# A change to a kernel

A Trainium2 kernel in raw Bass. Each change is traced through the code before it is run; then its result is given, and at the end why.

## The inputs

From the reference program:

~~~python
kernel_name = 'mk_hybrid_d1_jaxref_r8_59cd37'
~~~

The reference program's inputs, by name, type and shape:

~~~text
L0_attn_a_resid: float32 [16, 256, 128]
L0_attn_a_norm_w: float32 [128]
L0_attn_a_skip_w: float32 [256, 128]
L0_attn_a_in_w: float32 [256, 128]
L0_attn_a_conv_w: float32 [256, 1, 4]
L0_attn_a_conv_b: float32 [256]
L0_attn_a_wd1: float32 [64, 256]
L0_attn_a_wd2: float32 [256, 64]
L0_attn_a_wd2_b: float32 [256]
L0_attn_a_wb: float32 [16, 256]
L0_attn_a_wc: float32 [16, 256]
L0_attn_a_A_log: float32 [256, 16]
L0_attn_a_W_D: float32 [256]
L0_attn_a_out_w: float32 [128, 256]
L0_attn_b_W: float32 [400, 128]
L0_ffn_wqkv: float32 [2, 128, 1536]
L0_ffn_q_scale: float32 [2, 64]
L0_ffn_k_scale: float32 [2, 64]
L0_ffn_wo: float32 [2, 512, 128]
L0_ffn_ln_g: float32 [2, 128]
L0_ffn_ln_b: float32 [2, 128]
L0_ffn_w1: float32 [2, 128, 682]
L0_ffn_b1: float32 [2, 682]
L0_ffn_w2: float32 [2, 341, 128]
L0_ffn_b2: float32 [2, 128]
~~~

## The kernel

This version passes the check below. Parts that the changes do not touch are left out, as marked.

~~~python
from contextlib import ExitStack
import concourse.bass as bass
from concourse import mybir
P = 128
F32 = mybir.dt.float32
BF16 = mybir.dt.bfloat16
ALU = mybir.AluOpType
ACT = mybir.ActivationFunctionType
AX = mybir.AxisListType
NSEQ, L, D = 16, 256, 128
T = L // P
E, NS, DD, CONV = 256, 16, 64, 4
EC = E // P
GN = 2
NG = NS // GN
H, DH, W = 8, 64, 64
INNER = H * DH
HID = int(D * 4 * 2 / 3)
HC = (HID + P - 1) // P
HR = [min(P, HID - c * P) for c in range(HC)]
PH, PS = 16, 8
PG = PH // 4
LN_EPS = 1e-5
AHEAD = 2
LN_PARTS = 2
LN_PART = NSEQ // LN_PARTS
CALLS = 2
class Stream:
    def __init__(self, sem, steps):
        self.sem, self.steps = sem, steps
        self.index = {s: n for n, s in enumerate(steps)}
        assert len(self.index) == len(steps)
        self.at = 0
        self.credit = AHEAD * len(steps)
    def __call__(self, i, step):
        return (i + (AHEAD - 1)) * len(self.steps) + (self.index[step] + 1)
    def all(self, i):
        return (i + AHEAD) * len(self.steps)
    def done(self, step):
        assert self.steps[self.at % len(self.steps)] == step, (self.steps[self.at % len(self.steps)], step)
        self.at += 1
        return self.sem, 1
class Stages:
    def __init__(self, new_sem, name, order, stages):
        self.order = order.split()
        self.stage = {s: n for n, st in enumerate(stages) for s in st.split()}
        self.streams = [Stream(new_sem(f"{name}_{n}"), mine) if mine else None for n, mine in
                        enumerate([[s for s in self.order if self.stage[s] == n] for n in range(len(stages))])]
    def at(self, i, step):
        stream = self.streams[self.stage[step]]
        return stream.sem, stream(i, step)
    def done(self, step):
        return self.streams[self.stage[step]].done(step)
def run_windows(eng, stages, step, count):
    n = 1 + max(stages.stage.values())
    def window(k, parity, live):
        for s in stages.order:
            lag = stages.stage[s]
            if lag in live:
                step(s, k - lag, (parity - lag) % 2)
# ... lines 61 to 68 left out
F_STAGES = [
    "zc xT hT qk0 v0 sq0 ve0 v1 ve1 ss0 cl0 rn0 kn0 qa0 qb0 qs0 qk1 sq1 ss1 cl1 rn1 kn1 qa1 qb1 qs1 T00 "
    "Te00 T01 Te01 T10 Te10 T11 Te11",
    "s00 nm00 p00 pT000 pe000 o00 rs00 on00 s01 nm01 p01 pT010 pe010 o01 rs01 on01 s10 nm10 p10 pT100 "
    "pe100 pT101 pe101 o10 rs10 on10 s11 nm11 p11 pT110 pe110 pT111 pe111 o11 rs11 on11",
    "oT0 oe0 oT1 oe1 wo z1 sh hb st mv vv rv zb hn hnT he w1a g0 w1b g1 u1 w1c u0 w2 z2"]
F_ORDER = {
    "dve": "zc hT nm00 z1 ss0 cl0 nm01 rs00 st mv kn0 nm10 qa0 hn on00 ss1 cl1 nm11 pe101 rs01 on01 qs0 kn1 qa1 "
        "u1 rs10 on10 pe111 qs1 u0 rs11 on11 z2",
    "pe": "oT0 xT s00 oT1 qk0 wo pT000 v0 s01 sh o00 v1 s10 pT010 qk1 pT100 s11 pT101 hnT o01 w1a pT110 o10 w1b "
        "pT111 T00 w1c T01 o11 T10 w2 T11",
    "act": "oe0 oe1 p00 sq0 ve0 pe000 hb p01 pe010 p10 sq1 ve1 pe100 he p11 g0 pe110 g1 Te00 Te01 Te10 Te11",
    "pool": "rn0 vv rv qb0 rn1 qb1 zb"}
P_STAGES = [
    "zc xT xTe g abs min exp ln lg cum hg hi r1 mid mid2 lo hgT he v vc q0 qc0 q1 qc1 k0 kc0 k1 kc1",
    "bc00 e00 s00 ab00 u00 m00 rm00 p00 pT00 pe00 o00 bc01 e01 s01 ab01 u01 m01 rm01 p01 pT01 pe01 o01 "
    "bc02 e02 s02 ab02 u02 m02 rm02 p02 pT02 pe02 o02 bc03 e03 s03 ab03 u03 m03 rm03 p03 pT03 pe03 o03 "
    "bc10 e10 s10 ab10 u10 m10 rm10 p10 pT10 pe10 o10 bc11 e11 s11 ab11 u11 m11 rm11 p11 pT11 pe11 o11 "
    "bc12 e12 s12 ab12 u12 m12 rm12 p12 pT12 pe12 o12 bc13 e13 s13 ab13 u13 m13 rm13 p13 pT13 pe13 o13 "
    "ot0",
    "ot1 OT0 rn0 y0 OT1 rn1 y1 x"]
P_ORDER = {
    "dve": "ot1 zc u00 m00 rn0 rm00 y0 u01 m01 rn1 y1 u02 m02 rm01 pe00 min u03 rm02 pe01 m03 lg cum rm03 hg hi "
        "u10 pe02 m10 he rm10 u11 vc r1 pe03 m11 rm11 u12 m12 ot0 pe10 u13 rm12 pe11 m13 mid mid2 rm13 pe12 kc0 pe13 "
        "lo kc1",
    "pe": "bc00 s00 OT0 bc01 s01 OT1 bc02 s02 xT bc03 g s03 bc10 pT00 s10 o00 pT01 s11 o01 pT02 hgT bc11 s12 pT03 v "
        "bc12 s13 o02 o03 pT10 bc13 q0 pT11 o10 q1 pT12 o11 k0 pT13 o12 k1 o13",
    "act": "e00 ab00 e01 ab01 e02 xTe p00 ab02 abs e03 ab03 p01 exp ln ab10 p02 e10 ab11 p03 e11 ab12 e12 p10 "
        "ab13 p11 e13 qc0 p12 qc1 p13",
    "pool": "x"}
M_STAGES = [
    "sq me rr xr xT xTe xe xs skip gate u bc ue hi r1 mid2 mid lo z abs exp ln delta xx dx",
    "bB0 bC0 a0 c0 bx0 h0 hc0 y0 bB1 bC1 a1 c1 bx1 h1 hc1 y1 bB2 bC2 a2 c2 bx2 h2 hc2 y2 bB3 bC3 a3 c3 bx3 h3 hc3 y3 "
    "bB4 bC4 a4 c4 bx4 h4 hc4 y4 bB5 bC5 a5 c5 bx5 h5 hc5 y5 bB6 bC6 a6 c6 bx6 h6 hc6 y6 bB7 bC7 a7 c7 bx7 h7 hc7 y7",
    "ys yg out x"]
M_ORDER = {
    "dve": "ys bx0 xr h0 bx1 yg h1 bx2 x h2 bx3 h3 bx4 h4 bx5 ue h5 bx6 h6 r1 bx7 h7 lo delta",
    "pe": "bB0 bC0 bB1 xT bC1 bB2 xe bC2 bB3 out y0 skip bC3 bB4 u bc bC4 bB5 y1 bC5 bB6 y2 z y3 bC6 bB7 bC7 y4 y5 y6 y7",
    "act": "sq a0 c0 a1 c1 xTe a2 c2 a3 xs gate c3 a4 c4 hi a5 a6 c5 abs exp c6 mid2 mid a7 ln c7",
    "pool": "me rr hc0 hc1 hc2 hc3 hc4 hc5 hc6 xx hc7 dx"}
def run_layers(eng, stages, step, count):
    n = 1 + max(stages.stage.values())
    assert n == 3 and count % 2 == 0
    def window(k, parity, live, layer_of):
        for s in stages.order:
            lag = stages.stage[s]
            if lag in live:
                layer = layer_of(lag)
                step(s, layer, k - lag - layer * count, (parity - lag) % 2)
    for k in (1, 2):
        window(k, k % 2, range(k), lambda lag: 0)
    for layer in range(2):
        with eng.Fori(0, (count - 2) // 2) as p:
            for b in (1, 0):
                window(2 * p + (layer * count + 4 - b), b, range(n), lambda lag: layer)
        if layer == 0:
            for k in (count + 1, count + 2):
                window(k, k % 2, range(n), lambda lag: int(k - lag > count))
    for k in (2 * count + 1, 2 * count + 2):
        window(k, k % 2, range(k - 2 * count, n), lambda lag: 1)
def build(nc, ins, out):
    with ExitStack() as ctx:
        def sb(name, shape, dt=F32):
            return ctx.enter_context(nc.sbuf_tensor(name, shape, dt))
        m_ctx = ExitStack()
        def m_sb(name, shape, dt=F32):
            return m_ctx.enter_context(nc.sbuf_tensor(name, shape, dt))
        def sem(name):
            return ctx.enter_context(nc.semaphore(name))
        bank = [ctx.enter_context(nc.psum_tensor(f"bank{n}", [P, 512], F32)) for n in range(2)]
        pair = [ctx.enter_context(nc.psum_tensor(f"pair{n}", [P, 1024], F32)) for n in range(3)]
        X = sb("X", [P, NSEQ, L])
        Z = sb("Z", [P, NSEQ, L])
        ident = sb("ident", [P, P])
        identb = sb("identb", [P, P], BF16)
        sel = sb("sel", [96, 32, P], BF16)
# ... lines 145 to 160 left out
        stored = sem("stored")
        consts = [(ident[:], "ident"), (identb[:], "identb"), (sel[:], "sel"), (band[:], "band"), (tri[:], "tri"),
                  (shift[:], "shift"), (carry[:], "carry")]
        mw = dict(
# ... lines 165 to 169 left out
        m_A = sb("m_A", [P, EC, NS])
        m_a = sb("m_a", [P, 2, GN, EC, L])
        pe_m, act_m, dve_m, pool_m = (Stages(sem, "m_" + e, M_ORDER[e], M_STAGES) for e in ("pe", "act", "dve", "pool"))
        ln_stats, ln_z = sem("ln_stats"), sem("ln_z")
        ln_moments, ln_var, ln_centred, ln_rstd = (sem("ln_" + n) for n in ("moments", "var", "centred", "rstd"))
# ... lines 175 to 186 left out
        assert sorted(fw) == sorted(f_first + f_last)
        f_first_loaded = sem("f_first_loaded")
        f_last_loaded = sem("f_last_loaded")
        f_table = sem("f_table")
        zeroed = sem("zeroed")
        x_done = sem("x_done")
        pw = dict(wqk=sb("p_wqk", [P, 2, PG, P]), wv=sb("p_wv", [P, D]), wg=sb("p_wg", [P, PH]))
        consts += [(t[:], "p_" + n) for n, t in pw.items()]
        p_v = sb("p_v", [P, 2, T, PH, 32])
        p_g3 = sb("p_g3", [96, 2, L], BF16)
        m_taps = m_sb("m_taps", [P, CONV, E])
        consts += [(m_taps[:], "m_taps")]
        m_inc = m_sb("m_inc", [P, CONV, E])
        m_xT = m_sb("m_xT", [P, CONV - 1 + L])
        m_sq = m_sb("m_sq", [P, T, P])
        m_ss = m_sb("m_ss", [P, T])
        m_rr = m_sb("m_rr", [P, T])
        m_xr = m_sb("m_xr", [P, T, P])
        m_xs = m_sb("m_xs", [P, 2, EC, L])
        m_gate = m_sb("m_gate", [P, 2, EC, L])
        m_u = m_sb("m_u", [DD + 1, L])
        m_r = m_sb("m_r", [96, L])
        m_mid = m_sb("m_mid", [96, L], BF16)
        m_bc = m_sb("m_bc", [96, 2, L], BF16)
        m_t = m_sb("m_t", [P, 3, EC, L])
        m_delta = m_sb("m_delta", [P, 2, EC, L])
        m_dx = m_sb("m_dx", [P, 2, EC, L])
        m_xx = m_sb("m_xx", [P, 2, L])
        m_h = m_sb("m_h", [P, 2, GN, EC, L])
        m_c = m_sb("m_c", [P, 2, GN, L])
        m_hc = m_sb("m_hc", [P, 2, GN, EC, L])
        m_y = m_sb("m_y", [P, EC, L])
        m_yg = m_sb("m_yg", [P, EC, L])
        m_ctx.close()
        f_zc = m_sb("f_zc", [P, L])
        f_z1 = m_sb("f_z1", [P, L])
        f_sq = m_sb("f_sq", [P, 2 * INNER])
        f_ss = m_sb("f_ss", [P, 2 * H])
        f_cs = m_sb("f_cs", [P, 2 * H])
        f_rn = m_sb("f_rn", [P, 2 * H])
        f_kn = m_sb("f_kn", [P, 2, 2 * H, DH])
        f_qa = m_sb("f_qa", [P, 2, 2 * H, DH])
        f_qb = m_sb("f_qb", [P, 2, 2 * H, DH])
        f_qT = m_sb("f_qT", [P, 2, H, L])
        f_kT = m_sb("f_kT", [P, 2, H // 2, L])
        f_nm = m_sb("f_nm", [P, 2, 4])
        f_pT = m_sb("f_pT", [P, 2, 8, P])
        f_rs = m_sb("f_rs", [P, 4])
        f_o = m_sb("f_o", [P, 2, T, H, DH])
        f_oT = m_sb("f_oT", [P, INNER // P, L])
        f_hb = m_sb("f_hb", [P, T, P])
        f_st = m_sb("f_st", [P, T, 6])
        f_mv = m_sb("f_mv", [P, T, 2])
        f_ve = m_sb("f_ve", [P, T])
        f_rv = m_sb("f_rv", [P, T])
        f_hn = m_sb("f_hn", [P, T, P])
        f_hnT = m_sb("f_hnT", [P, L])
        f_g = m_sb("f_g", [P, HC, L])
        f_u = m_sb("f_u", [P, HC, L])
        f_zb = m_sb("f_zb", [P, L])
        m_ctx.close()
# ... lines 248 to 262 left out
        p_oT = sb("p_oT", [P, T, PG, P])
        p_rn = sb("p_rn", [P, T, PH])
        p_y = sb("p_y", [P, T, PH, PS])
        pe_p, act_p, dve_p, pool_p = (Stages(sem, "p_" + e, P_ORDER[e], P_STAGES) for e in ("pe", "act", "dve", "pool"))
        def credit(eng, *streams):
            for s in streams:
                for t in s.streams if isinstance(s, Stages) else [s]:
                    if t:
                        eng.sem_inc(t.sem, t.credit)
        def half(t, k):
            return t[:, 512 * k:512 * k + 512]
        m_x_ps = half(pair[0], 0).rearrange("p (c l) -> p c l", c=EC)
        m_xT_ps = bank[0][:, 0:L]
        m_u_ps = bank[0][0:DD, 0:L]
        m_bc_ps = bank[0][64:96, L:2 * L]
        m_y_ps = bank[1][:].rearrange("p (c l) -> p c l", c=EC)
        m_bx_ps = pair[2][:].rearrange("p (n c l) -> p n c l", n=GN, c=EC)
        def m_bcast(g, k):
            return (half(pair[0], 1) if k else half(pair[1], g % 2)).rearrange("p (n l) -> p n l", n=GN)
        def seq(t, i):
            return t[:, i - 1, :]
        def tiles(ap):
            return ap.rearrange("p (t d) -> p t d", t=T)
        def m_before(stages, i, step, g, back):
            return stages.at(i if g >= back else i - 1, f"{step}{(g - back) % NG}")
        M_LAST = NG - 1
        def m_pe(pe, s, i, b):
            k, g = s.rstrip("0123456789"), int("0" + s[len(s.rstrip("0123456789")):])
            if s == "xT":
                pe.wait_ge(*dve_m.at(i, "xr"))
                pe.wait_ge(*dve_m.at(i - 1, "lo"))
                for t in range(T):
                    mm = nc.tensor.transpose(m_xT_ps[:, t * P:t * P + P], m_xr[:, t, :], ident[:])
            elif s == "xe":
                pe.wait_ge(*act_m.at(i, "xTe"))
                pe.wait_ge(const_set, 15)
                pe.wait_ge(*dve_m.at(i - 1, "delta"))
                for c in range(EC):
                    for j in range(CONV):
                        mm = nc.tensor.matmul(m_x_ps[:, c, :], m_inc[:, j, c * P:c * P + P], m_xT[:, j:j + L],
                                              start=j == 0, stop=j == CONV - 1)
            elif s == "skip":
                pe.wait_ge(*act_m.at(i, "xs"))
                for c in range(EC):
                    mm = nc.tensor.matmul(m_x_ps[:, c, :], mw["skip_w"][:, c * P:c * P + P], m_xT[:, CONV - 1:],
                                          start=True, stop=True)
            elif s == "u" or s == "bc":
                pe.wait_ge(*act_m.at(i, "xs"))
                o, w = (m_u_ps, mw["wd1"]) if s == "u" else (m_bc_ps, mw["wbc"])
                for c in range(EC):
                    mm = nc.tensor.matmul(o, w[:, c, :], m_xs[:, b, c, :], start=c == 0, stop=c == EC - 1)
            elif s == "z":
                pe.wait_ge(const_set, 16)
                pe.wait_ge(*dve_m.at(i, "ue"))
                pe.wait_ge(*act_m.at(i, "gate"))
                for c in range(EC):
                    mm = nc.tensor.matmul(m_x_ps[:, c, :], mw["wd2"][:, c * P:c * P + P], m_u[:], start=True, stop=True)
            elif k == "bB" or k == "bC":
                pe.wait_ge(*dve_m.at(i, "lo"))
                pe.wait_ge(*(m_before(dve_m, i, "bx", g, 2) if k == "bB" else m_before(act_m, i, "c", g, 1)))
                c = "BC".index(k[1])
                for n in range(GN):
                    mm = nc.tensor.matmul(m_bcast(g, c)[:, n, :], sel[:, c * NS + g * GN + n, :], m_bc[:, b, :],
                                          start=True, stop=True)
            elif k == "y":
                pe.wait_ge(*pool_m.at(i, f"hc{g}"))
                if g == 0:
                    pe.wait_ge(*dve_m.at(i - 1, "x"))
                for n in range(GN):
                    mm = nc.tensor.matmul(bank[1][:], ident[:], m_hc[:, g % 2, n].rearrange("p c l -> p (c l)"),
                                          start=g == 0 and n == 0, stop=g == NG - 1 and n == GN - 1)
            elif s == "out":
                pe.wait_ge(*dve_m.at(i, "yg"))
                for t in range(T):
                    for c in range(EC):
                        mm = nc.tensor.matmul(bank[1][:, t * P:t * P + P], m_yg[:, c, t * P:t * P + P],
                                              mw["out_w"][:, c, :], start=c == 0, stop=c == EC - 1)
            mm.then_inc(*pe_m.done(s))
        def m_act(act, s, i, b, z_at):
            k, g = s.rstrip("0123456789"), int("0" + s[len(s.rstrip("0123456789")):])
            if s == "sq":
                act.wait_ge(*pool_m.at(i - 1, "me"))
                for t in range(T):
                    op = nc.scalar.activation(m_sq[:, t, :], tiles(seq(Z, z_at))[:, t, :], ACT.Square,
                                              accum_out=m_ss[:, t:t + 1])
            elif s == "xTe":
                act.wait_ge(*pe_m.at(i, "xT"))
                act.wait_ge(*pe_m.at(i - 1, "skip"))
                op = nc.scalar.activation(m_xT[:, CONV - 1:], m_xT_ps, ACT.Copy, scale=mw["norm_w"][:])
            elif s == "gate":
                act.wait_ge(*pe_m.at(i, "skip"))
                act.wait_ge(*dve_m.at(i - 2, "yg"))
                op = nc.scalar.activation(m_gate[:, b], m_x_ps, ACT.Silu)
                nc.scalar.preload_act_table_set("natural_log_exp_and_others")
            elif s == "xs":
                act.wait_ge(*pe_m.at(i, "xe"))
                act.wait_ge(*dve_m.at(i - 2, "ys"))
                for c in range(EC):
                    op = nc.scalar.activation(m_xs[:, b, c, :], m_x_ps[:, c, :], ACT.Silu, bias=mw["conv_b"][:, c:c + 1])
            elif s == "hi":
                act.wait_ge(*pe_m.at(i, "bc"))
                act.wait_ge(*pe_m.at(i - 2, f"bB{M_LAST}"))
                act.wait_ge(*pe_m.at(i - 2, f"bC{M_LAST}"))
                op = nc.scalar.activation(m_bc[64:96, b], m_bc_ps, ACT.Copy)
            elif s == "mid2":
                act.wait_ge(*dve_m.at(i, "r1"))
                op = nc.scalar.activation(m_bc[32:64, b], m_r[64:96], ACT.Copy)
            elif s == "mid":
                act.wait_ge(*dve_m.at(i - 1, "lo"))
                op = nc.scalar.activation(m_mid[64:96], m_r[64:96], ACT.Copy)
            elif s == "abs":
                act.wait_ge(*pe_m.at(i, "z"))
                op = nc.scalar.activation(m_t[:, 0], m_x_ps, ACT.Abs)
            elif s == "exp":
                act.wait_ge(*act_m.at(i, "abs"))
                op = nc.scalar.activation(m_t[:, 1], m_t[:, 0], ACT.Exp, scale=-1.0)
            elif s == "ln":
                act.wait_ge(*act_m.at(i, "exp"))
                act.wait_ge(*dve_m.at(i - 1, "delta"))
                op = nc.scalar.activation(m_t[:, 2], m_t[:, 1], ACT.Ln, bias=ones[:, 0:1])
            elif k == "a":
                act.wait_ge(const_set, 14)
                act.wait_ge(*dve_m.at(i, "delta"))
                act.wait_ge(*m_before(dve_m, i, "h", g, 2))
                for n in range(GN):
                    for c in range(EC):
                        op = nc.scalar.activation(m_a[:, g % 2, n, c, 1:L], m_delta[:, b, c, 1:L], ACT.Exp,
                                                  scale=m_A[:, c, g * GN + n:g * GN + n + 1])
            elif k == "c":
                act.wait_ge(*pe_m.at(i, f"bC{g}"))
                act.wait_ge(*m_before(pool_m, i, "hc", g, 2))
                op = nc.scalar.activation(m_c[:, g % 2], m_bcast(g, 1), ACT.Copy)
            op.then_inc(*act_m.done(s))
        def m_dve(dve, s, i, b, z_at):
            k, g = s.rstrip("0123456789"), int("0" + s[len(s.rstrip("0123456789")):])
            if s == "xr":
                dve.wait_ge(*pool_m.at(i, "rr"))
                dve.wait_ge(*pe_m.at(i - 1, "xT"))
                for t in range(T):
                    op = nc.vector.tensor_scalar(m_xr[:, t, :], tiles(seq(Z, z_at))[:, t, :], m_rr[:, t:t + 1],
                                                 float(D) ** 0.5, ALU.mult, ALU.mult)
            elif s == "ue":
                dve.wait_ge(*pe_m.at(i, "u"))
                dve.wait_ge(*pe_m.at(i - 1, "z"))
                op = nc.vector.tensor_copy(m_u[0:DD], m_u_ps)
            elif s == "r1":
                dve.wait_ge(*act_m.at(i, "hi"))
                dve.wait_ge(*act_m.at(i - 1, "mid"))
                op = nc.vector.tensor_tensor(m_r[64:96], m_bc_ps, m_bc[64:96, b], ALU.subtract)
            elif s == "lo":
                dve.wait_ge(*act_m.at(i, "mid2"))
                dve.wait_ge(*act_m.at(i, "mid"))
                op = nc.vector.tensor_tensor(m_bc[0:32, b], m_r[64:96], m_mid[64:96], ALU.subtract)
            elif s == "delta":
                dve.wait_ge(*act_m.at(i, "ln"))
                dve.wait_ge(*act_m.at(i - 2, f"a{M_LAST}"))
                op = nc.vector.scalar_tensor_tensor(out=m_delta[:, b], in0=m_x_ps, scalar=0.0, in1=m_t[:, 2],
                                                    op0=ALU.max, op1=ALU.add)
            elif k == "bx":
                dve.wait_ge(*pe_m.at(i, f"bB{g}"))
                dve.wait_ge(*pool_m.at(i, "dx"))
                dve.wait_ge(*m_before(dve_m, i, "h", g, 1))
                op = nc.vector.tensor_tensor(m_bx_ps, m_dx[:, b].unsqueeze(1).broadcast_to([P, GN, EC, L]),
                                             m_bcast(g, 0).unsqueeze(2).broadcast_to([P, GN, EC, L]), ALU.mult)
            elif k == "h":
                dve.wait_ge(*dve_m.at(i, f"bx{g}"))
                dve.wait_ge(*act_m.at(i, f"a{g}"))
                dve.wait_ge(*m_before(pool_m, i, "hc", g, 2))
                flat = "p n c l -> p (n c l)"
                op = nc.vector.tensor_tensor_scan(m_h[:, g % 2].rearrange(flat), m_a[:, g % 2].rearrange(flat),
                                                  pair[2][:], 0.0, ALU.mult, ALU.add)
            elif s == "ys":
                dve.wait_ge(*pe_m.at(i, f"y{M_LAST}"))
                for c in range(EC):
                    op = nc.vector.scalar_tensor_tensor(out=m_y[:, c, :], in0=m_xs[:, b, c, :], scalar=mw["W_D"][:, c:c + 1],
                                                        in1=m_y_ps[:, c, :], op0=ALU.mult, op1=ALU.add)
            elif s == "yg":
                dve.wait_ge(*dve_m.at(i, "ys"))
                dve.wait_ge(*pe_m.at(i - 1, "out"))
                op = nc.vector.tensor_tensor(m_yg[:], m_y[:], m_gate[:, b], ALU.mult)
            elif s == "x":
                dve.wait_ge(*pe_m.at(i, "out"))
                dve.wait_ge(*pool_m.at(i, "xx"))
                op = nc.vector.tensor_tensor(seq(X, z_at), m_xx[:, b], bank[1][:, 0:L], ALU.add)
            op.then_inc(*dve_m.done(s))
        def m_pool(pool, s, i, b, z_at):
            k, g = s.rstrip("0123456789"), int("0" + s[len(s.rstrip("0123456789")):])
            if s == "me":
                pool.wait_ge(*act_m.at(i, "sq"))
                pool.wait_ge(*dve_m.at(i - 1, "xr"))
                op = nc.gpsimd.tensor_tensor(m_rr[:], m_ss[:], eps_sum[:], ALU.add)
            elif s == "rr":
                pool.wait_ge(*pool_m.at(i, "me"))
                op = nc.gpsimd.tensor_tensor(m_rr[:], m_rr[:], mhalf[:, 0:T], ALU.pow)
            elif s == "xx":
                pool.wait_ge(*dve_m.at(i - 2, "x"))
                op = nc.gpsimd.tensor_tensor(m_xx[:, b], seq(X, z_at), seq(Z, z_at), ALU.add)
            elif s == "dx":
                pool.wait_ge(*dve_m.at(i, "delta"))
                pool.wait_ge(*dve_m.at(i - 2, f"bx{M_LAST}"))
                op = nc.gpsimd.tensor_tensor(m_dx[:, b], m_delta[:, b], m_xs[:, b], ALU.mult)
            elif k == "hc":
                pool.wait_ge(*dve_m.at(i, f"h{g}"))
                pool.wait_ge(*act_m.at(i, f"c{g}"))
                pool.wait_ge(*m_before(pe_m, i, "y", g, 2))
                for n in range(GN):
                    op = nc.gpsimd.tensor_tensor(m_hc[:, g % 2, n], m_h[:, g % 2, n],
                                                 m_c[:, g % 2, n].unsqueeze(1).broadcast_to([P, EC, L]), ALU.mult)
            op.then_inc(*pool_m.done(s))
        def ln_dve(dve, k, ready):
            dve.wait_ge(*ready)
            for i in range(NSEQ):
                for t in range(T):
                    op = nc.vector.bn_stats(lst[:, i, t, :], tiles(X[:, i, :])[:, t, :])
                op.then_inc(ln_stats, 1)
            for half_ in range(LN_PARTS):
                dve.wait_ge(ln_stats, k * NSEQ + (half_ + 1) * LN_PART)
                for i in range(half_ * LN_PART, (half_ + 1) * LN_PART):
                    for t in range(T):
                        op = nc.vector.bn_aggr(lmv[:, i, t, :], lst[:, i, t, :])
                op.then_inc(ln_moments, 1)
            for half_ in range(LN_PARTS):
                q = slice(half_ * LN_PART, (half_ + 1) * LN_PART)
                x, z = (v[:, q, :].rearrange("p i (t d) -> p (i t) d", t=T) for v in (X, Z))
                wide = [P, LN_PART * T, D]
                dve.wait_ge(ln_moments, k * LN_PARTS + half_ + 1)
                nc.vector.tensor_tensor(z, x, lmv[:, q, :, 0].rearrange("p i t -> p (i t)").unsqueeze(2)
                                        .broadcast_to(wide), ALU.subtract).then_inc(ln_centred, 1)
                dve.wait_ge(ln_centred, k * LN_PARTS + half_ + 1)
                dve.wait_ge(ln_rstd, k * LN_PARTS + half_ + 1)
                nc.vector.tensor_tensor(z, z, lrs[:, q, :].rearrange("p i t -> p (i t)").unsqueeze(2)
                                        .broadcast_to(wide), ALU.mult).then_inc(ln_z, LN_PART)
        def ln_pool(pool, k):
            for half_ in range(LN_PARTS):
                q = slice(half_ * LN_PART, (half_ + 1) * LN_PART)
                pool.wait_ge(ln_moments, k * LN_PARTS + half_ + 1)
                nc.gpsimd.tensor_tensor(lve[:, q, :], lmv[:, q, :, 1], eps[:].rearrange("p (i t) -> p i t", t=T),
                                        ALU.add).then_inc(ln_var, 1)
                pool.wait_ge(ln_var, k * LN_PARTS + half_ + 1)
                nc.gpsimd.tensor_tensor(lrs[:, q, :].rearrange("p i t -> p (i t)"),
                                        lve[:, q, :].rearrange("p i t -> p (i t)"),
                                        mhalf[:, 0:LN_PART * T], ALU.pow).then_inc(ln_rstd, 1)
        QK = pair[0][:].rearrange("p (x h d) -> p (x h) d", x=2, h=H)
        SC = pair[1][:].rearrange("p (j k) -> p j k", j=4)
        PT_PS = half(pair[2], 0)
        O_PS = half(pair[2], 1)
        KEYS = [(0, P), (P - W, L)]
        def slot(h):
            return (h % 2) * 2 + (h // 2) % 2
        def part_before(t, g):
            return (f"{t}{g - 1}" if g else f"{t - 1}1", 0) if (t, g) != (0, 0) else ("11", 1)
        def f_pe(pe, s, i, b, n):
            k, a = s.rstrip("0123456789"), [int(x) for x in s[len(s.rstrip("0123456789")):]]
            if s == "xT":
                pe.wait_ge(*dve_f.at(i, "zc"))
                pe.wait_ge(*act_f.at(i - 1, "Te11"))
                for t in range(T):
                    mm = nc.tensor.transpose(bank[0][:, t * P:t * P + P], f_zc[:, t * P:t * P + P], ident[:])
            elif k == "qk":
                t, = a
# ... lines 523 to 536 left out
            elif k == "T":
# ... lines 538 to 540 left out
                for c in range(4):
                    h = x * H + 2 * c
                    mm = nc.tensor.transpose(bank[0][:, c * P:c * P + P],
                                             f_qa[:, t, h:h + 2, :].rearrange("p h d -> p (h d)"), ident[:])
            elif k == "s":
                t, g = a
# ... lines 547 to 558 left out
            elif k == "pT":
# ... lines 560 to 566 left out
                for j in range(4):
                    mm = nc.tensor.transpose(PT_PS[:, j * P:j * P + P], f_p[:, t, j, y * P:y * P + P], ident[:])
            elif k == "o":
                t, g = a
# ... lines 571 to 579 left out
            elif k == "oT":
# ... lines 581 to 583 left out
                for c in range(4):
                    mm = nc.tensor.transpose(bank[1][:, c * P:c * P + P],
                                             f_o[:, b, t, 2 * c:2 * c + 2, :].rearrange("p h d -> p (h d)"), ident[:])
            elif s == "wo":
                pe.wait_ge(f_last_loaded, 16 * len(f_last) * n)
# ... lines 589 to 599 left out
            elif s == "hnT":
                pe.wait_ge(*dve_f.at(i, "hn"))
                for t in range(T):
                    mm = nc.tensor.transpose(bank[1][:, t * P:t * P + P], f_hn[:, t, :], ident[:])
            elif k == "w1a" or k == "w1b" or k == "w1c":
                todo = {"w1a": ((1, 0), (1, 1)), "w1b": ((1, 2), (0, 2)), "w1c": ((0, 0), (0, 1))}[k]
                pe.wait_ge(*{"w1a": act_f.at(i, "he"), "w1b": act_f.at(i, "g0"), "w1c": dve_f.at(i, "u1")}[k])
# ... lines 607 to 617 left out
        def f_act(act, s, i, b):
            k, a = s.rstrip("0123456789"), [int(x) for x in s[len(s.rstrip("0123456789")):]]
            if k == "sq":
                t, = a
                act.wait_ge(*pe_f.at(i, f"qk{t}"))
# ... lines 623 to 629 left out
            elif k == "Te":
# ... lines 631 to 633 left out
                T_PS = bank[0][:].rearrange("p (c k) -> p c k", c=4)
# ... lines 635 to 662 left out
            elif s == "he":
                act.wait_ge(*pe_f.at(i, "hnT"))
                op = nc.scalar.activation(f_hnT[:], bank[1][:, 0:L], ACT.Identity, bias=fw["lb"][:], scale=fw["lg"][:])
            elif s == "g0" or s == "g1":
                act.wait_ge(*pe_f.at(i, "w1a" if s == "g0" else "w1b"))
                for n, c in ((0, 0), (1, 1)) if s == "g0" else ((0, 2),):
# ... lines 669 to 671 left out
        def rotary_table(dve, n):
# ... lines 673 to 683 left out
            op.then_inc(f_table, 1)
        def f_dve(dve, s, i, b, z_at, n):
            k, a = s.rstrip("0123456789"), [int(x) for x in s[len(s.rstrip("0123456789")):]]
            if s == "kn0" and isinstance(z_at, int) and z_at == 1:
                rotary_table(dve, n)
            if s == "zc":
                dve.wait_ge(*pe_f.at(i - 1, "xT"))
                op = nc.vector.tensor_scalar(f_zc[:], seq(Z, z_at), 1.0, None, ALU.mult)
            elif s == "hT":
                dve.wait_ge(*pe_f.at(i, "xT"))
                dve.wait_ge(*pe_f.at(i - 1, "qk1"))
                dve.wait_ge(*pe_f.at(i - 1, "v1"))
                nc.vector.tensor_copy(f_hT[0:64, :], bank[0][0:64, 0:L])
                op = nc.vector.tensor_copy(f_hT[64:128, 1:L], bank[0][64:128, 0:L - 1])
            elif k == "ss":
                t, = a
                dve.wait_ge(*act_f.at(i, f"sq{t}"))
                op = nc.vector.tensor_reduce(f_ss[:], f_sq[:].rearrange("p (h d) -> p h d", h=2 * H), AX.X, ALU.add)
            elif k == "cl":
                t, = a
# ... lines 704 to 719 left out
            elif k == "qs":
                t, = a
                dve.wait_ge(*dve_f.at(i, f"qa{t}"))
                dve.wait_ge(*pool_f.at(i, f"qb{t}"))
                op = nc.vector.tensor_tensor(f_qa[:, t], f_qa[:, t], f_qb[:, t], ALU.add)
            elif k == "nm":
                t, g = a
# ... lines 727 to 745 left out
            elif s == "z1":
                dve.wait_ge(*pe_f.at(i, "wo"))
                dve.wait_ge(*pool_f.at(i - 1, "zb"))
                dve.wait_ge(*act_f.at(i - 1, "hb"))
                op = nc.vector.tensor_tensor(f_z1[:], seq(Z, z_at), bank[1][:, 0:L], ALU.add)
            elif s == "st":
                dve.wait_ge(*act_f.at(i, "hb"))
# ... lines 753 to 760 left out
            elif s == "hn":
                dve.wait_ge(*pool_f.at(i, "rv"))
                dve.wait_ge(*pe_f.at(i - 1, "hnT"))
                for t in range(T):
                    op = nc.vector.tensor_scalar(f_hn[:, t, :], f_hb[:, t, :], f_mv[:, t, 0:1], f_rv[:, t:t + 1],
                                                 ALU.subtract, ALU.mult)
            elif s == "u0" or s == "u1":
                dve.wait_ge(*(act_f.at(i, "g1") if s == "u1" else pe_f.at(i, "w1c")))
                for n, c in ((0, 0), (1, 1)) if s == "u0" else ((1, 2),):
                    r = HR[c]
                    op = nc.vector.scalar_tensor_tensor(out=f_u[0:r, c, :], in0=bank[1][0:r, n * L:n * L + L],
                                                        scalar=fw["b1"][0:r, 0, c:c + 1], in1=f_g[0:r, c, :],
                                                        op0=ALU.add, op1=ALU.mult)
            elif s == "z2":
                dve.wait_ge(*pe_f.at(i, "w2"))
                dve.wait_ge(*pool_f.at(i, "zb"))
                op = nc.vector.tensor_tensor(seq(Z, z_at), f_zb[:], bank[1][:, 0:L], ALU.add)
            op.then_inc(*dve_f.done(s))
        def f_pool(pool, s, i, b):
            k, a = s.rstrip("0123456789"), [int(x) for x in s[len(s.rstrip("0123456789")):]]
            if k == "rn":
                t, = a
                pool.wait_ge(*dve_f.at(i, f"cl{t}"))
                pool.wait_ge(*(dve_f.at(i, "kn0") if t else dve_f.at(i - 1, "kn1")))
                op = nc.gpsimd.tensor_tensor(f_rn[:], f_cs[:], mhalf[:], ALU.pow)
            elif k == "qb":
                t, = a
                pool.wait_ge(*dve_f.at(i, f"kn{t}"))
                pool.wait_ge(*dve_f.at(i - 1, f"qs{t}"))
                for e in range(2):
                    o = slice(32 * e, 32 * e + 32)
                    op = nc.gpsimd.tensor_tensor(
                        f_qb[:, t, :, o].rearrange("p (x h) d -> p x h d", x=2),
                        f_kn[:, t, :, 32 - 32 * e:64 - 32 * e].rearrange("p (x h) d -> p x h d", x=2),
# ... lines 795 to 807 left out
        def p_head(g, j):
            return 4 * g + j
        def p_place(g, j):
            return 2 * (g // 2) + j % 2, 2 * (g % 2) + j // 2
        OT_PS = bank[1][:].rearrange("p (g q) -> p g q", g=PG)
        O_HEADS = bank[0][:].rearrange("p (h d) -> p h d", h=PH)
        def p_before(stages, i, step, t, g, back):
            n = PG * t + g - back
            return stages.at(i if n >= 0 else i - 1, f"{step}{n % (T * PG) // PG}{n % PG}")
        P_LAST = f"{T - 1}{PG - 1}"
        def p_pe(pe, s, i, b):
            k, a = s.rstrip("0123456789"), [int(x) for x in s[len(s.rstrip("0123456789")):]]
            if s == "xT":
                pe.wait_ge(*dve_p.at(i, "zc"))
                pe.wait_ge(*dve_p.at(i - 1, "kc1"))
                pe.wait_ge(*dve_p.at(i - 2, "y1"))
                for t in range(T):
                    mm = nc.tensor.transpose(bank[0][:, t * P:t * P + P], p_zc[:, t * P:t * P + P], ident[:])
            elif s == "g":
                pe.wait_ge(*act_p.at(i, "xTe"))
                mm = nc.tensor.matmul(bank[0][0:PH, 0:L], pw["wg"][:], p_xT[:], start=True, stop=True)
            elif s == "hgT":
# ... lines 830 to 845 left out
            elif k == "bc":
                t, g = a
                n = P * (t + 1)
                pe.wait_ge(*dve_p.at(i, "lo"))
                pe.wait_ge(*p_before(act_p, i, "e", t, g, 1))
                for j in range(4):
# ... lines 852 to 881 left out
            elif k == "OT":
                t, = a
                pe.wait_ge(*dve_p.at(i, "ot1"))
                pe.wait_ge(*(dve_p.at(i, "y0") if t else dve_p.at(i, "ot0")))
                for g in range(PG):
                    mm = nc.tensor.transpose(bank[0][:, g * P:g * P + P], p_oT[:, t, g, :], ident[:])
            mm.then_inc(*pe_p.done(s))
        def p_act(act, s, i, b):
            k, a = s.rstrip("0123456789"), [int(x) for x in s[len(s.rstrip("0123456789")):]]
            if s == "xTe":
                act.wait_ge(*pe_p.at(i, "xT"))
                act.wait_ge(*pe_p.at(i - 1, "v"))
                act.wait_ge(*pe_p.at(i - 1, "k1"))
# ... lines 895 to 898 left out
            elif s == "exp":
                act.wait_ge(*act_p.at(i, "abs"))
                op = nc.scalar.activation(p_t[:, 1], p_t[:, 0], ACT.Exp, scale=-1.0)
            elif s == "ln":
                act.wait_ge(*act_p.at(i, "exp"))
                act.wait_ge(*dve_p.at(i - 1, "lg"))
                op = nc.scalar.activation(p_t[:, 2], p_t[:, 1], ACT.Ln, bias=ones[0:PH, 0:1])
# ... lines 906 to 913 left out
            elif k == "e":
                t, g = a
                n = P * (t + 1)
                act.wait_ge(*pe_p.at(i, f"bc{t}{g}"))
                act.wait_ge(*dve_p.at(i, "he"))
                act.wait_ge(*p_before(dve_p, i, "u", t, g, 2))
# ... lines 920 to 938 left out
            op.then_inc(*act_p.done(s))
        def p_dve(dve, s, i, b, z_at):
            k, a = s.rstrip("0123456789"), [int(x) for x in s[len(s.rstrip("0123456789")):]]
            if s == "zc":
                dve.wait_ge(ln_z, 3 * NSEQ)
                dve.wait_ge(*pe_p.at(i - 1, "xT"))
                op = nc.vector.tensor_scalar(p_zc[:], seq(Z, z_at), 1.0, None, ALU.mult)
            elif s == "min":
                dve.wait_ge(*act_p.at(i, "abs"))
                dve.wait_ge(*dve_p.at(i - 1, "hg"))
                op = nc.vector.tensor_scalar(p_t[:, 3], bank[0][0:PH, 0:L], 0.0, None, ALU.min)
            elif s == "lg":
                dve.wait_ge(*act_p.at(i, "ln"))
                dve.wait_ge(*dve_p.at(i, "min"))
                op = nc.vector.tensor_tensor(p_t[:, 4], p_t[:, 3], p_t[:, 2], ALU.subtract)
# ... lines 954 to 960 left out
            elif s == "hi":
                dve.wait_ge(*dve_p.at(i, "hg"))
                dve.wait_ge(*pe_p.at(i - 2, "bc" + P_LAST))
                op = nc.vector.tensor_copy(p_g3[0:PH, b], p_hg[:])
            elif s == "r1":
                dve.wait_ge(*dve_p.at(i, "hi"))
                op = nc.vector.tensor_tensor(p_t[:, 4], p_hg[:], p_g3[0:PH, b], ALU.subtract)
            elif s == "mid":
                dve.wait_ge(*dve_p.at(i, "r1"))
                op = nc.vector.tensor_copy(p_mid[:], p_t[:, 4])
            elif s == "mid2":
                dve.wait_ge(*dve_p.at(i, "r1"))
                op = nc.vector.tensor_copy(p_g3[32:32 + PH, b], p_t[:, 4])
            elif s == "lo":
                dve.wait_ge(*dve_p.at(i, "mid"))
                op = nc.vector.tensor_tensor(p_g3[64:64 + PH, b], p_t[:, 4], p_mid[:], ALU.subtract)
            elif s == "he":
# ... lines 978 to 1030 left out
        def p_pool(pool, s, i, b, x_at):
            pool.wait_ge(*dve_p.at(i, "y1"))
            nc.gpsimd.tensor_tensor(seq(X, x_at), seq(X, x_at), p_y[:].rearrange("p t h d -> p (t h d)"),
                                    ALU.add).then_inc(*pool_p.done(s))
        block = ctx.enter_context(nc.Block())
        @block.sync
# ... lines 1037 to 1059 left out
        NC = len(consts)
        @block.tensor
        def _(pe):
            credit(pe, pe_m, pe_f, pe_p)
            pe.wait_ge(loaded, 16 * NC)
            run_windows(pe, pe_m, lambda s, i, b: m_pe(pe, s, i, b), NSEQ)
            for call in range(CALLS):
                if call:
                    run_windows(pe, pe_p, lambda s, i, b: p_pe(pe, s, i, b), NSEQ)
                run_layers(pe, pe_f, lambda s, layer, at, b: f_pe(pe, s, (2 * call + layer) * NSEQ + at, b,
                                                                  2 * call + layer + 1), NSEQ)
# ... lines 1071 to 1086 left out
        def _(dve):
# ... lines 1088 to 1097 left out
            for call in range(CALLS):
# ... lines 1099 to 1105 left out
                for half_ in range(LN_PARTS):
                    q = slice(half_ * LN_PART, (half_ + 1) * LN_PART)
                    nc.vector.tensor_tensor(X[:, q, :], X[:, q, :], Z[:, q, :], ALU.add).then_inc(x_done, LN_PART)
                if call == 0:
                    ln_dve(dve, 2, (x_done, NSEQ))
        @block.gpsimd
        def _(pool):
            credit(pool, pool_m, pool_f, pool_p)
            nc.gpsimd.memset(ones[:], 1.0).then_inc(const_set, 1)
            nc.gpsimd.memset(mhalf[:], -0.5).then_inc(const_set, 1)
            nc.gpsimd.memset(m_xT[:, 0:CONV - 1], 0.0).then_inc(const_set, 1)
            nc.gpsimd.memset(m_a[:, :, :, :, 0:1], 0.0).then_inc(const_set, 1)
            nc.gpsimd.memset(f_hT[:, 0:1], 0.0).then_inc(const_set, 1)
            nc.gpsimd.memset(f_v[:, :, :, :, DH:DH + 1].rearrange("p b t h d -> p (b t) h d"), 1.0).then_inc(const_set, 1)
            nc.gpsimd.memset(f_p[:], 0.0).then_inc(const_set, 1)
            nc.gpsimd.memset(p_v[:, :, :, :, 0:PS + 1].rearrange("p b t h d -> p (b t) h d"), 1.0).then_inc(const_set, 1)
            nc.gpsimd.memset(p_v[:, :, :, :, PS + 1:].rearrange("p b t h d -> p (b t) h d"), 0.0).then_inc(const_set, 1)
            nc.gpsimd.memset(p_g3[:], 0.0).then_inc(const_set, 1)
            nc.gpsimd.memset(eps[:], LN_EPS).then_inc(const_set, 1)
            nc.gpsimd.memset(eps_sum[:], LN_EPS * D).then_inc(const_set, 1)
            pool.wait_ge(const_set, 12)
            ln_pool(pool, 0)
            run_windows(pool, pool_m, lambda s, i, b: m_pool(pool, s, i, b, i), NSEQ)
            ln_pool(pool, 1)
            for call in range(CALLS):
                if call:
                    run_windows(pool, pool_p, lambda s, i, b: p_pool(pool, s, i, b, i), NSEQ)
                    ln_pool(pool, 3)
                pool.wait_ge(*(pool_p.at(NSEQ, "x") if call else dve_m.at(NSEQ, "x")))
                for b in range(2):
                    nc.gpsimd.memset(f_qT[:, b], 0.0).then_inc(zeroed, 1)
                run_layers(pool, pool_f, lambda s, layer, at, b: f_pool(pool, s, (2 * call + layer) * NSEQ + at, b), NSEQ)
                if call == 0:
                    pool.wait_ge(*dve_f.at(2 * NSEQ, "z2"))
                    for b in range(2):
                        nc.gpsimd.memset(p_qT[:, b], 0.0).then_inc(zeroed, 1)
                    ln_pool(pool, 2)
def shape_constants(np, bf16):
# ... lines 1144 to 1171 left out
    def chunks(w):
        return w.reshape(-1, P, w.shape[-1]).transpose(1, 0, 2)
    def col(v):
        return v.reshape(-1, P).T
# ... lines 1176 to 1211 left out
def kernel(**inputs):
# ... lines 1213 to 1220 left out
    for name, v in arrays.items():
        v = np.ascontiguousarray(v)
        feeds[f"in_{name}"] = v
        ins[name] = nc.dram_tensor(f"in_{name}", v.shape, mb.dt.from_np(v.dtype), kind="ExternalInput").ap()
    out = nc.dram_tensor("out_x", (NSEQ, L, D), F32, kind="ExternalOutput").ap()
# ... lines 1226 to 1229 left out
~~~

## The check

Each version is built for the chip and then run in the instruction-level simulator with its race detector on. The run must end, and the outputs must be finite and agree with the reference within bounds. A version can fail by a data race, a semaphore race, a deadlock, NaN or inf, wrong values, a read of memory that it has not written, or a refusal by the build. The simulator fills memory that was never written with NaN and refuses most reads of bytes that still belong to an earlier tile. The race detector takes semaphore waits and drains, with what follows from them, as order. Queue order serves between TensorE's matmuls and transposes, except in the row-tile case below; on another engine it does not order a compute instruction's write after an earlier compute instruction's read, whatever the distance. It also counts as data races, when nothing orders them, two engines on one PSUM bank and 32-partition quadrant, reads included; two matmuls from different row tiles of one tiling mode into one bank and quadrant; and two Pool instructions in which different Q7 cores both read or both write the same 16 partitions, the cores being counted from each operand's start partition. A wait on an engine's compute instruction covers its earlier compute instructions. Most reads of SBUF or PSUM bytes last written under another tensor's name are refused, padding included.

## Change 1, to the kernel above

~~~diff
--- before.py
+++ after.py
@@ -97,15 +97,17 @@
         "ab13 p11 e13 qc0 p12 qc1 p13",
     "pool": "x"}
 M_STAGES = [
-    "sq me rr xr xT xTe xe xs skip gate u bc ue hi r1 mid2 mid lo z abs exp ln delta xx dx",
-    "bB0 bC0 a0 c0 bx0 h0 hc0 y0 bB1 bC1 a1 c1 bx1 h1 hc1 y1 bB2 bC2 a2 c2 bx2 h2 hc2 y2 bB3 bC3 a3 c3 bx3 h3 hc3 y3 "
-    "bB4 bC4 a4 c4 bx4 h4 hc4 y4 bB5 bC5 a5 c5 bx5 h5 hc5 y5 bB6 bC6 a6 c6 bx6 h6 hc6 y6 bB7 bC7 a7 c7 bx7 h7 hc7 y7",
-    "ys yg out x"]
+    "sq me rr xr xT xTe xe xs skip gate u bc ue hi r1 mid2 mid lo z abs exp ln delta bB0 bC0",
+    "a0 c0 bx0 h0 hc0 y0 bB1 bC1 a1 c1 bx1 h1 hc1 y1 bB2 bC2 a2 c2 bx2 h2 hc2 y2 bB3 bC3 a3 c3 bx3 h3 hc3 y3 "
+    "bB4 bC4 a4 c4 bx4 h4 hc4 y4 bB5 bC5 a5 c5 bx5 h5 hc5 y5 bB6 bC6 a6 c6 bx6 h6 hc6 y6 bB7 bC7 a7 c7 bx7 h7 "
+    "xx dx",
+    "ys yg out x y7 hc7"]
 M_ORDER = {
-    "dve": "ys bx0 xr h0 bx1 yg h1 bx2 x h2 bx3 h3 bx4 h4 bx5 ue h5 bx6 h6 r1 bx7 h7 lo delta",
-    "pe": "bB0 bC0 bB1 xT bC1 bB2 xe bC2 bB3 out y0 skip bC3 bB4 u bc bC4 bB5 y1 bC5 bB6 y2 z y3 bC6 bB7 bC7 y4 y5 y6 y7",
-    "act": "sq a0 c0 a1 c1 xTe a2 c2 a3 xs gate c3 a4 c4 hi a5 a6 c5 abs exp c6 mid2 mid a7 ln c7",
-    "pool": "me rr hc0 hc1 hc2 hc3 hc4 hc5 hc6 xx hc7 dx"}
+    "dve": "bx0 h0 bx1 xr h1 ys bx2 h2 bx3 h3 yg bx4 h4 bx5 ue h5 bx6 r1 h6 delta bx7 lo h7 x",
+    "pe": "bB1 bC1 y7 xT bB2 bC2 bB3 xe y0 bC3 bB4 skip y1 bC4 u bB5 bc bB6 y2 z bC5 y3 bC6 bB7 y4 out bC7 y5 bB0 "
+        "bC0 y6",
+    "act": "a0 sq a1 c0 c1 xTe a2 a3 c2 xs c3 a4 a5 gate hi c4 a6 c5 abs exp ln c6 a7 mid2 mid c7",
+    "pool": "dx hc7 me xx rr hc0 hc1 hc2 hc3 hc4 hc5 hc6"}
 def run_layers(eng, stages, step, count):
     n = 1 + max(stages.stage.values())
     assert n == 3 and count % 2 == 0
@@ -290,6 +292,8 @@
             k, g = s.rstrip("0123456789"), int("0" + s[len(s.rstrip("0123456789")):])
             if s == "xT":
                 pe.wait_ge(*dve_m.at(i, "xr"))
+                if not isinstance(i, int) or i > 2:
+                    pe.wait_ge(*dve_m.at(i - 2, "x"))
                 pe.wait_ge(*dve_m.at(i - 1, "lo"))
                 for t in range(T):
                     mm = nc.tensor.transpose(m_xT_ps[:, t * P:t * P + P], m_xr[:, t, :], ident[:])
@@ -327,15 +331,17 @@
             elif k == "y":
                 pe.wait_ge(*pool_m.at(i, f"hc{g}"))
                 if g == 0:
-                    pe.wait_ge(*dve_m.at(i - 1, "x"))
+                    pe.wait_ge(*dve_m.at(i - 1, "ys"))
                 for n in range(GN):
                     mm = nc.tensor.matmul(bank[1][:], ident[:], m_hc[:, g % 2, n].rearrange("p c l -> p (c l)"),
                                           start=g == 0 and n == 0, stop=g == NG - 1 and n == GN - 1)
             elif s == "out":
                 pe.wait_ge(*dve_m.at(i, "yg"))
+                if not isinstance(i, int) or i < NSEQ:
+                    pe.wait_ge(*dve_m.at(i + 1, "lo"))
                 for t in range(T):
                     for c in range(EC):
-                        mm = nc.tensor.matmul(bank[1][:, t * P:t * P + P], m_yg[:, c, t * P:t * P + P],
+                        mm = nc.tensor.matmul(bank[0][:, t * P:t * P + P], m_yg[:, c, t * P:t * P + P],
                                               mw["out_w"][:, c, :], start=c == 0, stop=c == EC - 1)
             mm.then_inc(*pe_m.done(s))
         def m_act(act, s, i, b, z_at):
@@ -443,7 +449,7 @@
             elif s == "x":
                 dve.wait_ge(*pe_m.at(i, "out"))
                 dve.wait_ge(*pool_m.at(i, "xx"))
-                op = nc.vector.tensor_tensor(seq(X, z_at), m_xx[:, b], bank[1][:, 0:L], ALU.add)
+                op = nc.vector.tensor_tensor(seq(X, z_at), m_xx[:, b], bank[0][:, 0:L], ALU.add)
             op.then_inc(*dve_m.done(s))
         def m_pool(pool, s, i, b, z_at):
             k, g = s.rstrip("0123456789"), int("0" + s[len(s.rstrip("0123456789")):])
~~~

### Trace

**Step 1, the hunks.**
- M_STAGES: `bB0 bC0` move to lag 0; `xx dx` move to lag 1; `y7 hc7` move to lag 2, beside `ys yg out x`.
- M_ORDER: all four queues are reordered, so each stream's length and indices change.
- `xT`: adds a PE wait on `dve_m.at(i - 2, "x")`, guarded by `i > 2` or a non-integer `i`. It touches bank[0] columns 0:L.
- `y0`: its wait changes from `x` to `ys` of i-1 (bank[1]).
- `out`: adds a wait on `dve_m.at(i + 1, "lo")`, and its output moves from bank[1] to bank[0] columns 0:L.
- `x`: reads bank[0] instead of bank[1].

**Step 2, streams and credit.** Credits are `AHEAD * len(steps)` and values come from `(i + (AHEAD - 1)) * len(self.steps) + (self.index[step] + 1)`. Both follow the new lists. DVE's lag-2 stream is now ys, yg, x: length 3, credit 6. For i=1, ys gives 7, yg 8, x 9. PE's lag-2 stream is y7, out: credit 4, with out(1) giving 6. `done` asserts the same order as the lists, so the counts are consistent.

**Step 3, bank[1] and y.** Is bank[1] reused too early? In window k, PE issues y7(k-2) and later y0(k-1). y0 waits `dve_m.at(i - 1, "ys")`, which is ys(k-2), and ys waits y7 of its own sequence. Since `x` no longer reads bank[1], ys is the last reader. The relaxed wait is enough.

y7(k-2) needs hc7(k-2). Pool issues that after dx(k-1), which needs only delta(k-1) of the previous window. That path moves.

**Step 4, the moved bB0, bC0, dx and xx.** bB0(k) waits lo(k) and, through `m_before(dve_m, i, "bx", g, 2)`, bx6(k-1). bC0(k) waits c7(k-1). DVE issues lo(k) before h7, and lo needs mid2 and mid, which ACT issues after a7. a7 needs h5, which DVE has before lo. c7 needs bC7(k-1), which precedes bB0 on PE. No cycle appears there.

dx(k-1) opens Pool's window k, and bx0(k-1) opens DVE's. bx0 waits dx, and dx's bx7 wait names k-3. That closes. xx(k-1) waits x(k-3), which belongs to the previous window.

Could delta(k) overwrite m_delta[b] while dx(k-2) still reads it? bx0(k-2), earlier on DVE, waited for that dx. No.

**Step 5, the new wait in xT.** The window runs `step(s, k - lag, (parity - lag) % 2)` for each s in queue order. xT has lag 0, so window k issues xT(k). `x` and `out` have lag 2, so window k issues x(k-2) and out(k-2). Which comes first on PE? Its list reads:

`"bB1 bC1 y7 xT bB2 bC2 bB3 xe y0 bC3 bB4 skip y1 ... y4 out bC7 y5 bB0 "`

xT is fourth; out stands far behind it.

Now by hand:
- Windows 1 and 2: sequences 1 and 2 are in flight. Lag 2 has no sequence 0 to serve, so out and x do no sequence. If the windows are unrolled with integer `i`, xT(1) and xT(2) skip the wait. If `i` were an expression, x(-1) or x(0) would be met by the credit: at i=0 the value is 6.
- Window 3: PE reaches xT(3). Whether `i` is the integer 3 or a loop expression, the guard is true. The wait is `dve_m.at(1, "x")`, value 9. The semaphore holds 6, then 7 after ys(1) and 8 after yg(1).
- The ninth increment comes only from x(1), last in DVE's window 3. Its first line is `dve.wait_ge(*pe_m.at(i, "out"))`, which is out(1), value 6 on PE's lag-2 stream. y7(1) takes that stream to 5.
- out(1) is issued by PE in the same window 3, behind xT(3).

The Trainium skill's architecture page gives each engine its own instruction stream and program counter; its TensorE page lets only LDWEIGHTS be pulled ahead, with matmuls in program order. A matmul of `out` therefore cannot overtake the blocked transpose. The cycle is xT(3) → x(1) → out(1) → xT(3).

**Step 6, can anything else supply the count?** Does another increment reach that DVE semaphore? `done` is called only for this stream's own steps: ys, yg and x. ys(2) belongs to window 4. Credit is a fixed 6, and `credit` adds it per stream once. Lines 61 to 68 of run_windows are left out, but the printed `window` fixes that for any k with lags 0 and 2 live, out(k-2) follows xT(k) on PE. So the cycle does not depend on how windows are grouped into loops. A middle window, k=9, would repeat it: xT(9) waits x(7), and out(7) is behind it.

**Step 7, bank[0] beyond the cycle.** `out` waits lo(i+1), hence lo(k-1) in window k, issued in the previous window; that wait passes. But PE has already issued xT(k), u(k) and bc(k) by then. ue(k) is covered because z, ahead of out, waits it. hi(k) is covered by bC6's wait on c5, later on ACT than hi.

r1(k) on DVE reads m_bc_ps, bank[0] partitions 64:96, after bx6. The waits ahead of out reach bx5 (bB7), ue (z) and hc4 (y4), and none reaches r1(k). So out's write of bank[0] on all quadrants against r1's read would be an unordered PSUM bank access. It needs an executed out, and the first one, out(1), sits behind the blocked xT(3). This fault is never reached.

**Step 8, races in windows 1 and 2 or early window 3.** xe(k) waits delta(k-1), skip waits xs(k), and z waits gate(k), so pair[0] half 0 is ordered. bC writes half 1, a different bank. m_bc is guarded by hi's waits on bB7 and bC7 of i-2. xs(k) waits ys(k-2), which follows hc7(k-2) and so Pool's earlier dx(k-2). h1's wait on hc7 of the previous sequence is met by Pool's second step. No earlier fault appears.

**Step 9, weighing.** The wait cycle in window 3 is certain on every schedule and is met before the possible bank[0] race between out and r1. The forecast is that the run stops with PE at xT(3), DVE at x(1) or at an earlier step that needs PE, and the other engines waiting behind them.

Verdict before the run: it deadlocks (chance of passing: 2 in 100).

### Result

The version deadlocked.

~~~text
DeadlockException: Deadlock detected!
simulate(): machine quiescent with 5 timeline(s) still parked — deadlock:
  Core 0: PE waits for DVE, DVE waits for PE.
  The program has branches, so an instruction said to be still to come may never run.
  Core 0: PE is stuck at I-371 (EventSemaphore, just before kernel.py:299): m_dve_2 (Sem111) is 7 and must be >= 9. DVE I-9635 (TensorScalarPtr, kernel.py:443) adds 1 on each pass of its loop, and DVE is stuck in that loop at I-9639; 11 more instructions would add to it.
  Core 0: DVE is stuck at I-9639 (EventSemaphore, just before kernel.py:431): m_pe_1 (Sem105) is 65 and must be >= 66. PE I-347 (Matmult, kernel.py:329) adds 1 on each pass of its loop, and PE is stuck in that loop at I-371; 62 more instructions would add to it.
  Core 0: ACT is stuck at I-6171 (RegisterAlu, just before kernel.py:357): m_pe_0 (Sem104) is 32 and must be >= 33. PE I-373 (Matmult, kernel.py:299) would add 1, but comes 2 instructions after I-371, where PE is stuck; 15 more instructions would add to it.
  Core 0: SP is stuck at I-105 (EventSemaphore, just before kernel.py:1056): f_pe_0 (Sem121) is 18 and must be >= 157. PE I-832 (Matmult, kernel.py:526) would add 1, but comes 276 instructions after I-371, where PE is stuck; 143 more instructions would add to it.
  Core 0: PL is stuck at I-14226 (RegisterAlu, just before kernel.py:475): m_dve_1 (Sem110) is 52 and must be >= 54. DVE I-9576 (TensorTensor, kernel.py:431) adds 1 on each pass of its loop, and DVE is stuck in that loop at I-9639; 47 more instructions would add to it.
~~~

## Trying a fix

Step 5 found it: PE holds at xT(3), m_dve_2 being 7 of x(1)'s 9; DVE's bx2(2) needs bB2(2), m_pe_1's 66, queued behind. The last finishable `x` is i-3's. Step 7's hidden race needs `out` to await r1(i+2), bank[0]'s last reader.

~~~diff
--- before.py
+++ after.py
@@ -293,6 +293,6 @@
             if s == "xT":
                 pe.wait_ge(*dve_m.at(i, "xr"))
-                if not isinstance(i, int) or i > 2:
-                    pe.wait_ge(*dve_m.at(i - 2, "x"))
+                if not isinstance(i, int) or i > 3:
+                    pe.wait_ge(*dve_m.at(i - 3, "x"))
                 pe.wait_ge(*dve_m.at(i - 1, "lo"))
                 for t in range(T):
@@ -338,6 +338,6 @@
             elif s == "out":
                 pe.wait_ge(*dve_m.at(i, "yg"))
-                if not isinstance(i, int) or i < NSEQ:
-                    pe.wait_ge(*dve_m.at(i + 1, "lo"))
+                if not isinstance(i, int) or i < NSEQ - 1:
+                    pe.wait_ge(*dve_m.at(i + 2, "r1"))
                 for t in range(T):
                     for c in range(EC):
~~~

In window k, xT(k) now awaits x(k-3) of the previous window, and out(k-2) awaits r1(k). r1 needs hi, h5 and bB6, all fed by PE steps ahead of out, so no new cycle appears. For sequences 15 and 16 the wait on yg covers r1(16) and the preceding x. m_y stays ordered through out, then y7. The remaining risk lies in left-out lines that load or reuse memory after this phase. Chance of passing: 87 in 100.

The patched version passed the check.

The run confirms that the two edits together pass; the patched version was not run on a chip. Neither edit was tested alone, so the `r1` wait is not proven separately. The patch cures the fault and keeps the change's stages, queue orders and bank[0] output. It makes `out`, and the PE steps queued behind it, wait for r1(i+2). The wait on x(i-3) could instead be deleted: xr(i) follows it on DVE.

## Why change 1 failed

An in-order queue must not wait for a step that needs one of its own later steps, in the same window or a later one. Here the code's queue order decides, with the TensorE page's rule that matmuls stay in program order. A chip would therefore hang too (not run). Before the change `out` and `x` used bank[1], so `xT` on bank[0] needed no wait for `x`. Once bank[0] is shared, its last reader must also be ordered before `out` writes it.

The trace in hindsight. Step 5 decided it, and its values 9, 6 and 5 recount correctly. Step 3 has one false phrase: dx(k-1) "needs only delta(k-1)". The code also waits `dve_m.at(i - 2, f"bx{M_LAST}")`, that is bx7(k-3), as step 4 says; this is harmless. Step 1 is also wrong that each stream's length and indices change: the DVE and ACT streams keep their lengths, and DVE's lag-1 and lag-2 streams keep their indices too; the PE and Pool streams change length. Step 2's counts are not affected.

Step 6 named the left-out run_windows lines. The message has PE stuck inside a loop, which settles step 5's choice between an integer and a loop expression. Step 9 left DVE's stopping place open; it is bx2(2), so yg(1) is not reached.

Step 7's second fault, out(k-2) against r1(k) in bank[0], holds in the printed waits, but no run showed it. The patched version orders that pair.

To carry over. When a wait is added to a step of an in-order queue, or the queue is reordered, find what produces the awaited value and check whether that producer depends on a later step of the same queue, in the same window or a later one.
